# A change to a kernel

A Trainium2 kernel in raw Bass. Each change is traced through the code before it is run; then its result is given, and at the end why.

## The inputs

The reference program's inputs, by name, type and shape:

~~~text
L0_attn_x: float32 [2, 1024, 128]
L0_attn_Wq: float32 [128, 128]
L0_attn_Wk: float32 [128, 128]
L0_attn_Wv: float32 [128, 128]
L0_attn_Wo: float32 [128, 128]
L0_attn_W_down_kv: float32 [128, 32]
L0_attn_W_up_k: float32 [32, 128]
L0_attn_W_up_v: float32 [32, 128]
L0_ffn_router_w: float32 [128, 8]
L0_ffn_w1: float32 [8, 128, 512]
L0_ffn_w2: float32 [8, 512, 128]
L1_attn_attn_norm_w: float32 [128]
L1_attn_Wq: float32 [128, 1024]
L1_attn_Wk: float32 [128, 1024]
L1_attn_Wv: float32 [128, 1024]
L1_attn_Wo: float32 [1024, 128]
L1_attn_attn_out_norm_w: float32 [128]
L1_attn_mlp_norm_w: float32 [128]
L1_attn_Wgate: float32 [128, 512]
L1_attn_Wup: float32 [128, 512]
L1_attn_Wdown: float32 [512, 128]
L1_ffn_router_w: float32 [8, 128]
L1_ffn_wg: float32 [8, 128, 512]
L1_ffn_wu: float32 [8, 128, 512]
L1_ffn_wd: float32 [8, 512, 128]
~~~

## The kernel

This version passes the check below. Parts that the changes do not touch are left out, as marked.

~~~python
from contextlib import ExitStack
import numpy as np
import concourse.bass as bass
from concourse import mybir
ALU = mybir.AluOpType
ACT = mybir.ActivationFunctionType
AX = mybir.AxisListType.X
F32 = mybir.dt.float32
BF16 = mybir.dt.bfloat16
I32 = mybir.dt.int32
P = 128
B, S, D = 2, 1024, 128
T = B * S
NT = T // P
# ... lines 15 to 17 left out
GH = 4
NG = B * H0 // GH
LAT = 32
SCALE0 = 1.0 / (np.sqrt(np.float32(D)) + np.float32(1e-8))
# ... lines 22 to 26 left out
TWO_ONES = float(np.array([0x3F803F80], np.uint32).view(np.float32)[0])
def load_stack(sp, dram, stack, group, half, loaded):
    for a in range(NPART):
        sp.dma_start(stack[a * NPART * HD:(a + 1) * NPART * HD, half, 0, :, :],
                     dram["parts"][0, half, group, a, :, :, :].unsqueeze(0).to_broadcast([NPART, HD, GH, S])
                     ).then_inc(loaded, 16)
    keys = dram["parts"][1, half, group, :, :, :, :].rearrange("k r h t -> (k r) h t")
    sp.dma_start(stack[0:KR, half, 1, :, :], keys.unsqueeze(0).to_broadcast([NPART, NPART * HD, GH, S])).then_inc(loaded, 16)
def host_constants():
    i = np.arange(S, dtype=np.float32)
    p = np.arange(P)
    c = np.float32(-DECAY)
    ramp = np.stack([np.exp(c * i), np.exp(-c * i)]).astype(np.float32)
    u = np.arange(2 * S - P)[None, :] - (S - P) - p[:, None]
    bound = (np.float32(CLAMP) * np.exp(-c * u.astype(np.float32))).astype(np.float32)
    rest = np.where(u > 0, np.exp(2 * c * u.astype(np.float32)), 1.0).astype(np.float32)
    ident = np.eye(P, dtype=np.float32)
    before = (p[:, None] < p[None, :]).astype(np.float32)
# ... lines 45 to 51 stand in the diff
    }
def attention_setup(nc, mem, dram, io):
    with ExitStack() as ctx:
        sb, ps, sem = tools(nc, ctx)
        wq, wk, wv = (sb(n, [P, D]) for n in ("wq", "wk", "wv"))
        wd, wu = sb("wd", [P, LAT]), sb("wu", [LAT, 2, D])
        wkv, wkv_t, l_t = sb("wkv", [P, D]), sb("wkv_t", [P, D]), sb("l_t", [LAT, P])
        w_qk, w_val = sb("w_qk", [P, 2, D]), sb("w_val", [P, D])
# ... lines 60 to 65 left out
        bank = [ps(f"setup{i}", [P, 512]) for i in range(8)]
# ... lines 67 to 76 left out
        block = ctx.enter_context(nc.Block())
# ... lines 78 to 140 left out
        def _(act):
# ... lines 142 to 146 left out
            for c in range(4):
                act.wait_ge(transposed, c + 1)
                act.copy(x_t[:, c * 512:(c + 1) * 512], bank[c][:, :]).then_inc(x_copied, 1)
# ... lines 150 to 154 left out
            def first_part(n):
                act.wait_ge(scaled, 2 * n + 2)
                act.copy(parts[:, n, 0, :], full[:, n % 2, :]).then_inc(part0, 1)
            def second_part(n):
                act.wait_ge(left1, n + 1)
                act.copy(parts[:, n, 1, :], left[:, n % 2, :]).then_inc(part1, 1)
# ... lines 161 to 164 left out
            for t in range(NT):
                if t % 4 == 0:
                    act.wait_ge(valued, t // 4 + 1)
                last = act.copy(
# ... lines 169 to 180 left out
        def _(pool):
            pool.memset(stack0[64:96, :, 1, :, :].bitcast(F32), TWO_ONES).then_inc(rows_set, 1)
        @block.vector
        def _(dve):
            dve.memset(ones[:, :], 1.0).then_inc(ones_in, 1)
            dve.wait_ge(weights_in, 6 * 16)
            dve.tensor_tensor(wkv[:, :], wk[:, :], wv[:, :], ALU.add).then_inc(kv_summed, 1)
# ... lines 188 to 232 left out
            dve.tensor_scalar(mem["clamps"][:, :], limits[:, 0:1], -1.0, 1.0, ALU.mult, ALU.add).then_inc(judged, 1)
def tools(nc, ctx, last=False):
# ... lines 235 to 241 left out
    def sb(name, shape, dt=F32):
        return ctx.enter_context(nc.sbuf_tensor(f"{name}_{stage}", shape, dt))
    def ps(name, shape, dt=F32):
        return ctx.enter_context(nc.psum_tensor(f"{name}_{stage}", shape, dt))
    def sem(name):
        taken.append(ctx.enter_context(nc.semaphore(f"{name}_{stage}")))
        return taken[-1]
# ... lines 249 to 260 left out
def attention_scores(nc, mem, dram):
    with ExitStack() as ctx:
        sb, ps, sem = tools(nc, ctx)
        NU = SB * GH + SB // 2
        HALF = S // 2
# ... lines 266 to 285 left out
        stacks_in = [[sem(f"stacks_in{half}_{i}") for i in range(3)] for half in range(2)]
# ... lines 287 to 292 left out
        weighted, o_copied, o_turned, o_inv, o_done = sem("weighted"), sem("o_copied"), sem("o_turned"), sem("o_inv"), sem("o_done")
        block = ctx.enter_context(nc.Block())
# ... lines 295 to 298 left out
        unit_at = {u: n for n, u in enumerate(units)}
        def first(g):
# ... lines 301 to 310 left out
        for n, (kind, tile, h) in enumerate(units):
# ... lines 312 to 319 left out
        def merge(begin, early):
# ... lines 321 to 323 left out
            for n, step in enumerate(steps):
# ... lines 325 to 332 left out
        orders = {(begin, early): merge(begin, early) for begin in (0, EARLY) for early in (0, EARLY)}
        finish_at = {key: key[0] + sum(kind == "row" for kind, _, _ in order[:order.index(("turn", 0, 0))])
                     for key, order in orders.items()}
        product_order = [(kind, tile) for kind, tile, half in schedule + tail if kind == "late" or (kind == "weigh" and half == 1)]
# ... lines 337 to 347 left out
        def _(sp):
            with sp.If(sp.value_load(mem["clamps"][0:1, 0:1], min_val=0, max_val=1) == 0):
                def load(g):
                    for half in range(2):
                        load_half(g, half)
                def load_half(g, half):
                    load_stack(sp, dram, stack[g.third], g.n, half, stacks_in[half][g.third])
                def store_neg(g):
                    sp.wait_ge(neg_copied, g.n + 1)
                    for half in range(2):
                        sp.dma_start(stack[g.third][KR:KR + NPART, half, 0, :, :].rearrange("k h (t c) -> k (h t) c", c=P),
# ... lines 359 to 379 left out
        def _(pe):
            with pe.If(pe.value_load(mem["clamps"][0:1, 0:1], min_val=0, max_val=1) == 0):
                def row_unit(g, n):
                    tile, h, part = n // (2 * GH), n // 2 % GH, n % 2
                    if n == 0:
                        pe.wait_ge(stacks_in[0][g.third], (g.round + (g.third != 0)) * LOADS * 16)
                        if not first(g):
                            pe.wait_ge(neg_copied, g.n)
                    if not (first(g) and n < 2):
                        pe.wait_ge(row_done, g.n * NA + n - 1)
                    pe.matmul(row[:, n % 2, :], stack[g.third][0:KR, 0, 0, h, tile * P:(tile + 1) * P],
                              stack[g.third][0:KR, 0, 1, h, part * HALF:(part + 1) * HALF],
                              start=True, stop=True).then_inc(row_ready, 1)
                def wide_row_unit(n):
# ... lines 394 to 396 left out
                    for part in range(2):
# ... lines 398 to 405 left out
                def column_unit(g, n):
# ... lines 407 to 413 left out
                    if kind == "tile":
                        at = tile * P
# ... lines 416 to 420 left out
                    else:
                        for c in range(2 * GH):
                            at, hh = (2 * tile + c // GH) * P, c % GH
# ... lines 424 to 426 left out
                def weigh(g, tile, part):
                    if tile == 0 and part == 0:
                        pe.wait_ge(v_staged, g.n + 1)
                        if not first(g):
                            pe.wait_ge(o_done, g.n)
# ... lines 432 to 482 left out
        def _(act):
            with act.If(act.value_load(mem["clamps"][0:1, 0:1], min_val=0, max_val=1) == 0):
                def finish(g):
# ... lines 486 to 488 left out
                    act.copy(o_t[:, :], out_ps[:, :]).then_inc(o_copied, 1)
# ... lines 490 to 509 left out
        def _(pool):
            with pool.If(pool.value_load(mem["clamps"][0:1, 0:1], min_val=0, max_val=1) == 0):
# ... lines 512 to 516 left out
                def body(g, nxt, before, after, begin, early):
# ... lines 518 to 522 left out
                    for n, (kind, tile, h) in enumerate(units):
                        if kind == "tile" and h == GH - 1:
                            at = tile * P
# ... lines 526 to 545 left out
        def _(dve):
            with dve.If(dve.value_load(mem["clamps"][0:1, 0:1], min_val=0, max_val=1) == 0):
                def row_unit(g, n):
                    tile, h, part = n // (2 * GH), n // 2 % GH, n % 2
                    dve.wait_ge(row_ready, g.n * NA + n + 1)
                    at = S - P - tile * P + part * HALF
                    dve.sem_inc(dve_passed, 1)
                    dve.tensor_tensor_reduce(junk[:, n % 2, :], row[:, n % 2, :], rest[:, at:at + HALF], 1.0, LOWEST,
                                             ALU.mult, ALU.max, top[:, 0, h, tile, part:part + 1]).then_inc(row_done, 1)
# ... lines 555 to 581 left out
                def finish(g):
                    dve.wait_ge(o_turned, g.n + 1)
                    out = out_ps[:, :].rearrange("p (t h r) -> p t h r", t=SB, h=GH)
                    if not first(g):
                        dve.wait_ge(o_done, g.n)
                    dve.reciprocal(recip[:, :, :], out[:, :, :, HD]).then_inc(o_inv, 1)
                    dve.wait_ge(o_inv, g.n + 1)
                    dve.tensor_tensor(o_src[:, g.n, :, :].rearrange("p t (h r) -> p t h r", r=HD), out[:, :, :, 0:HD],
                                      recip[:, :, :].unsqueeze(3).to_broadcast([P, SB, GH, HD]), ALU.mult).then_inc(o_done, 1)
# ... lines 591 to 609 left out
def attention_general(nc, mem, dram, io):
    with ExitStack() as ctx:
        sb, ps, sem = tools(nc, ctx)
# ... lines 613 to 618 left out
        loaded, tables, set_up, scored, steps, maxed, exped, turned, t_copied, weighted, done = (
            sem(n) for n in ("loaded", "tables", "set_up", "scored", "steps", "maxed", "exped", "turned", "t_copied",
# ... lines 621 to 623 left out
        block = ctx.enter_context(nc.Block())
# ... lines 625 to 639 left out
        def _(sp):
            with general(sp):
                sp.dma_start(bound[:, :], io["c_bound"]).then_inc(tables, 16)
                sp.wait_ge(tables, 16)
                with sp.Fori(0, NG) as g:
                  with sp.Fori(0, GH) as h:
                    hold(sp, done, g * (GH * SB) + h * SB + 1)
                    for a in range(NPART):
                        sp.dma_start(queries[a * NPART * HD:(a + 1) * NPART * HD, :],
                                     parts[0, 0, g, a, :, h, :].unsqueeze(0).to_broadcast([NPART, HD, S])).then_inc(loaded, 16)
                    sp.dma_start(keys[0:KR, :], parts[1, 0, g, :, :, h, :].rearrange("k r t -> (k r) t")
                                 .unsqueeze(0).to_broadcast([NPART, NPART * HD, S])).then_inc(loaded, 16)
# ... lines 652 to 674 left out
        def _(act):
            def body(g, h, shift, n):
                hold(act, maxed, n + 1)
                act.activation(prob[:, :], clean[:, :], ACT.Exp, bias=neg[:, 0:1], accum_out=denom[:, 0:1]).then_inc(exped, 1)
            with general(act):
                head_tiles(act, body)
        @block.vector
        def _(dve):
            def body(g, h, shift, n):
# ... lines 684 to 689 left out
                def at(table):
                    return table[:, bass.ds(shift * P, S)]
                dve.tensor_copy(clean[:, :], at(low)).then_inc(steps, 1)
# ... lines 693 to 706 left out
            with general(dve):
                dve.wait_ge(tables, 16)
                dve.tensor_scalar(low[:, :], bound[:, :], -1.0, None, ALU.mult).then_inc(set_up, 1)
                dve.wait_ge(set_up, 1)
# ... lines 711 to 723 left out
def attention_output(nc, mem, io):
    with ExitStack() as ctx:
        sb, ps, sem = tools(nc, ctx)
# ... lines 727 to 730 left out
        loaded, turned, copied, projected, added = (sem(n) for n in ("wo_in", "turned", "copied", "projected", "added"))
        stat_steps = sem("stat_steps")
        ident, o_src, x, y = mem["ident"], mem["o_src"], mem["x_tok"], mem["y"]
        block = ctx.enter_context(nc.Block())
        @block.sync
        def _(sp):
            sp.dma_start(wo[:, :], io["L0_attn_Wo"]).then_inc(loaded, 16)
            load_expert_weights(sp, mem, io, 0)
            sp.wait_ge(loaded, 16)
        @block.tensor
        def _(pe):
            pe.wait_ge(loaded, 16)
            for c in range(NT // 4 + 1):
                if c < NT // 4:
                    pe.wait_ge(ordered, c + 1)
                    if c >= 2:
                        pe.wait_ge(copied, c - 1)
                    for k in range(4):
                        last = pe.transpose(turned_ps[c % 2][:, k * P:(k + 1) * P], o_tok[:, 4 * c + k, :], ident[:, :])
                    last.then_inc(turned, 1)
                if c:
                    n = c - 1
                    pe.wait_ge(copied, n + 1)
                    if n >= 2:
                        pe.wait_ge(added, n - 1)
                    for k in range(4):
                        last = pe.matmul(out_ps[n % 2][:, k * P:(k + 1) * P], a_t[:, n % 2, k * P:(k + 1) * P],
                                         wo[:, :], start=True, stop=True)
                    last.then_inc(projected, 1)
        @block.scalar
        def _(act):
            for c in range(NT // 4):
                act.wait_ge(turned, c + 1)
                if c >= 2:
                    act.wait_ge(projected, c - 1)
                act.copy(a_t[:, c % 2, :], turned_ps[c % 2][:, :]).then_inc(copied, 1)
        @block.vector
        def _(dve):
            for c in range(NT // 4):
                b, t = 4 * c // SB, 4 * c % SB
                dve.tensor_copy(o_tok[:, 4 * c:4 * c + 4, :].rearrange("p t (g r) -> p g t r", r=GH * HD),
                                o_src[:, b * (NG // B):(b + 1) * (NG // B), t:t + 4, :]).then_inc(ordered, 1)
            step = Steps(dve, stat_steps)
            for c in range(NT // 4):
                dve.wait_ge(projected, c + 1)
                dve.tensor_tensor(y[:, 4 * c:4 * c + 4, :], x[:, 4 * c:4 * c + 4, :],
                                  out_ps[c % 2][:, :].rearrange("p (t d) -> p t d", d=D), ALU.add).then_inc(added, 1)
                dve.wait_ge(added, c + 1)
                statistics(dve, mem, step, range(4 * c, 4 * c + 4))
def layer_norm(nc, mem, out=None, io=None, weight=None):
    with ExitStack() as ctx:
        sb, ps, sem = tools(nc, ctx)
        mv = mem["mv"]
        var, std, inv = sb("var", [P, NT]), sb("std", [P, NT]), sb("inv", [P, NT])
        bank = [ps(f"norm_ps{i}", [P, 512]) for i in range(4)]
# ... lines 786 to 794 left out
        block = ctx.enter_context(nc.Block())
        @block.vector
        def _(dve):
            step = Steps(dve, steps)
            dve.tensor_scalar(var[:, :], mv[:, :, 1], EPS, None, ALU.add).then_inc(var_in, 1)
            dve.wait_ge(std_in, 1)
            step(dve.reciprocal(inv[:, :], std[:, :]))
            if weight is not None:
                step(dve.tensor_tensor(square[:, :], inv[:, :], inv[:, :], ALU.mult))
                step(dve.tensor_tensor(square[:, :], square[:, :], mv[:, :, 1], ALU.mult))
                dve.tensor_scalar(mean[:, :], square[:, :], EPS, None, ALU.add).then_inc(var_in, 1)
# ... lines 806 to 817 left out
        def _(act):
            act.wait_ge(var_in, 1)
            act.activation(std[:, :], var[:, :], ACT.Sqrt).then_inc(std_in, 1)
            if weight is not None:
                act.wait_ge(var_in, 2)
                act.activation(std2[:, :], mean[:, :], ACT.Sqrt).then_inc(std_in, 1)
            if out is None:
                for c in range(NT // 4):
                    act.wait_ge(turned, c + 1)
                    act.copy(target[:, c * 512:(c + 1) * 512], bank[c][:, :]).then_inc(copied, 1)
        if out is None:
            @block.tensor
            def _(pe):
                for t in range(NT):
                    pe.wait_ge(ready, t + 1)
                    last = pe.transpose(bank[t // 4][:, t % 4 * P:t % 4 * P + P], to_turn[:, t, :], ident[:, :])
                    if t % 4 == 3:
                        last.then_inc(turned, 1)
        if out is not None or weight is not None:
            @block.sync
            def _(sp):
                if weight is not None:
                    sp.dma_start(w_row[:, :], io[weight].rearrange("(a d) -> a d", a=1).to_broadcast([P, D])).then_inc(w_in, 16)
                    sp.wait_ge(w_in, 16)
                    return
                for c in range(4):
                    sp.wait_ge(normed, NT // 4 * (c + 1))
                    sp.dma_start(out.rearrange("b (t p) d -> p (b t) d", p=P)[:, 4 * c:4 * c + 4, :],
                                 x[:, 4 * c:4 * c + 4, :]).then_inc(stored, 16)
                sp.wait_ge(stored, 64)
# ... lines 848 to 852 left out
def route(nc, mem, io, layer):
# ... lines 854 to 857 left out
    with ExitStack() as ctx:
        sb, ps, sem = tools(nc, ctx)
# ... lines 860 to 863 left out
        before, ones = sb("before", [P, P], BF16), sb("ones", [P, P], BF16)
# ... lines 865 to 872 left out
        slot, own, is_kept, at, out_at = (sb(n, [P, NT]) for n in ("slot", "own", "is_kept", "at", "out_at"))
# ... lines 874 to 886 left out
        loaded, zeroed, set_up, routed, steps, exp_in, exped = (
# ... lines 888 to 893 left out
        block = ctx.enter_context(nc.Block())
        @block.sync
        def _(sp):
            sp.dma_start(before_f[:, :], io["c_before"]).then_inc(loaded, 16)
            sp.dma_start(order[:, :], io["c_order"]).then_inc(loaded, 16)
            sp.dma_start(number[:, :], io["c_number"]).then_inc(loaded, 16)
            sp.dma_start(token[:, :], io["c_token"]).then_inc(loaded, 16)
            if layer == 0:
                sp.dma_start(router[:, :], io["L0_ffn_router_w"]).then_inc(loaded, 16)
            else:
                sp.dma_start(router_e[:, :], io["L1_ffn_router_w"]).then_inc(loaded, 16)
            sp.wait_ge(set_up, 2)
            for r in range(0, rows, 4 * P):
                sp.dma_start(table[r:r + 4 * P, :].rearrange("(p k) d -> p k d", k=4), empty[:, :, :]).then_inc(zeroed, 16)
            for r in range(0, K * T, 4 * P):
                sp.dma_start(mem[f"results{layer}"][r:r + 4 * P, :].rearrange("(p k) d -> p k d", k=4),
                             empty[:, :, 0:D]).then_inc(cleared, 16)
            sp.wait_ge(zeroed, 16 * (rows // (4 * P)))
            sp.wait_ge(cleared, 16 * (K * T // (4 * P)))
        @block.tensor
        def _(pe):
            pe.wait_ge(loaded, 80)
# ... lines 916 to 934 left out
        def _(act):
            act.wait_ge(exp_in, 1)
            act.activation(e_x[:, :, :], left[:, :, :], ACT.Exp).then_inc(exped, 1)
            for k in range(K):
                act.copy(rows_x[k][:, :, 0:D], x[:, :, :]).then_inc(numbered, 1)
        def wide(a):
            return a.unsqueeze(2).to_broadcast([P, NT, E])
        def tiles(a):
            return a.unsqueeze(1).to_broadcast([P, NT, E])
        @block.vector
        def _(dve):
            step = Steps(dve, steps)
            dve.wait_ge(loaded, 80)
# ... lines 948 to 950 left out
            dve.memset(empty[:, :, 0:D], 0.0).then_inc(set_up, 1)
            dve.memset(empty[:, :, D:RW].bitcast(I32), 4 * T).then_inc(set_up, 1)
# ... lines 953 to 958 left out
            step(dve.tensor_reduce(denom[:, :], e_x[:, :, :], AX, ALU.add), dve.tensor_reduce(mx[:, :], e_x[:, :, :], AX, ALU.max))
# ... lines 960 to 967 left out
            if layer == 1:
                step(dve.scalar_tensor_tensor(left[:, :, :], pick[0][:, :, :], -2.0, e_x[:, :, :], ALU.mult, ALU.add))
# ... lines 970 to 972 left out
                step(dve.tensor_tensor(denom[:, :], prob1[:, :], prob2[:, :], ALU.add))
                step(dve.tensor_scalar(denom[:, :], denom[:, :], 1e-6, None, ALU.add))
# ... lines 975 to 977 left out
                step(dve.tensor_tensor(prod[:, :, :], pick[0][:, :, :], wide(prob1[:, :]), ALU.mult),
                     dve.tensor_tensor(left[:, :, :], pick[1][:, :, :], wide(prob2[:, :]), ALU.mult),
                     dve.tensor_tensor(same[:, :, :], pick[0][:, :, :], pick[1][:, :, :], ALU.add))
                step(dve.tensor_tensor(weight[:, :, :], prod[:, :, :], left[:, :, :], ALU.add))
                step(dve.scalar_tensor_tensor(weight[:, :, :], same[:, :, :], -1.0, weight[:, :, :], ALU.add, ALU.add))
                step(dve.memset(found[:, :], 0))
                for n in range(BITS // 2):
# ... lines 985 to 987 left out
                    step(dve.tensor_tensor(
                        reach[:, :, :, :], weight[:, :, :].unsqueeze(1).to_broadcast([P, 3, NT, E]),
                        cand[:, :, :].bitcast(F32).unsqueeze(2).to_broadcast([P, 3, NT, E]), ALU.is_ge))
                    with nc.allow_low_precision(reason="counts up to NT are exact"):
                        dve.tensor_reduce(counts[:, :, :], reach[:, :, :, :].rearrange("p c t e -> p c e t"),
                                          AX, ALU.add).then_inc(count_in, 1)
# ... lines 994 to 996 left out
                    with nc.allow_low_precision(reason="up to three times a power of two is exact"):
                        step(dve.tensor_reduce(added[:, :], holds[:, :, :].rearrange("p c e -> p e c"), AX, ALU.add))
# ... lines 999 to 1002 left out
                with nc.allow_low_precision(reason="counts up to NT are exact"):
                    dve.tensor_reduce(count[:, :], above[:, :, :].rearrange("p t e -> p e t"), AX, ALU.add).then_inc(count_in, 1)
                dve.wait_ge(count_out, BITS // 2 + 1)
                step(dve.tensor_scalar(room[:, :], count_ps[:, 0, :], -1.0, float(cap), ALU.mult, ALU.add))
            else:
                step(dve.tensor_copy(picked_b[:, :, :], pick[0][:, :, :]))
            def earlier(n):
# ... lines 1010 to 1013 left out
                while d < NT:
                    step(dve.tensor_tensor(b[:, d:NT, :], a[:, d:NT, :], a[:, 0:NT - d, :], ALU.add),
                         dve.tensor_copy(b[:, 0:d, :], a[:, 0:d, :]))
                    a, b, d = b, a, 2 * d
                step(dve.tensor_tensor(place[:, :, :], a[:, :, :], place_ps[:, :, :], ALU.add))
            earlier(0)
            if layer == 1:
                step(dve.tensor_tensor(fit[:, :, :], place[:, :, :], tiles(room[:, :]), ALU.is_lt))
                step(dve.tensor_tensor(fit[:, :, :], fit[:, :, :], picked_b[:, :, :], ALU.mult))
                step(dve.tensor_tensor(kept[:, :, :], fit[:, :, :], above[:, :, :], ALU.add))
                step(dve.tensor_copy(picked_b[:, :, :], kept[:, :, :]))
                earlier(1)
            for k in range(K):
                step(dve.tensor_tensor(prod[:, :, :], pick[k][:, :, :], place[:, :, :], ALU.mult))
                step(dve.tensor_reduce(slot[:, :], prod[:, :, :], AX, ALU.add))
                step(dve.tensor_tensor(prod[:, :, :], pick[k][:, :, :], tiles(number[:, :]), ALU.mult))
                step(dve.tensor_reduce(own[:, :], prod[:, :, :], AX, ALU.add))
                if layer == 0:
                    step(dve.tensor_scalar(is_kept[:, :], slot[:, :], float(cap), None, ALU.is_lt))
                else:
                    step(dve.tensor_tensor(prod[:, :, :], pick[k][:, :, :], kept[:, :, :], ALU.mult))
                    step(dve.tensor_reduce(is_kept[:, :], prod[:, :, :], AX, ALU.add))
                step(dve.tensor_scalar(slot[:, :], slot[:, :], float(cap - 1), None, ALU.min))
                step(dve.scalar_tensor_tensor(at[:, :], own[:, :], float(cap), slot[:, :], ALU.mult, ALU.add))
                step(dve.tensor_scalar(out_at[:, :], is_kept[:, :], -far, far, ALU.mult, ALU.add))
                step(dve.tensor_tensor(out_at[:, :], out_at[:, :], at[:, :], ALU.add))
                step(dve.tensor_copy(out_index[k][:, :], out_at[:, :]),
                     dve.tensor_scalar(rows_x[k][:, :, D].bitcast(I32), token[:, :], k * T, None, ALU.add),
# ... lines 1042 to 1044 left out
        def _(pool):
            pool.wait_ge(zeroed, 16 * (rows // (4 * P)))
            for k in range(K):
                pool.wait_ge(index_in, k + 1)
                pool.wait_ge(numbered, k + 1)
                for t in range(NT):
                    pool.indirect_dma_start(table[:, :], bass.IndirectOffsetOnAxis(out_index[k][:, t:t + 1], 0),
                                            rows_x[k][:, t, :], None, bounds_check=rows - 1, oob_is_err=False).then_inc(sent, 16)
            pool.wait_ge(sent, 16 * NT * K)
# ... lines 1054 to 1056 left out
def load_expert_weights(sp, mem, io, layer):
    names = expert_names(layer)
    up, down, loaded = mem["up_w"], mem["down_w"], mem[f"weights_in{layer}"]
    for j, name in enumerate(names[:-1]):
        sp.dma_start(up[:, j, :, :], io[f"L{layer}_ffn_{name}"].rearrange("e d f -> d e f")).then_inc(loaded, 16)
    sp.dma_start(down[:, :, :], io[f"L{layer}_ffn_{names[-1]}"].rearrange("e (c p) d -> p (e c) d", p=P)).then_inc(loaded, 16)
def experts(nc, mem, io, layer):
# ... lines 1064 to 1069 left out
    def pieces(e):
        at = e * cap
        while at < (e + 1) * cap:
            end = min((at // P + 1) * P, (e + 1) * cap)
            yield at // P, at % P, at % P + end - at
            at = end
    with ExitStack() as ctx:
        sb, ps, sem = tools(nc, ctx)
# ... lines 1078 to 1090 left out
        block = ctx.enter_context(nc.Block())
        @block.sync
        def _(sp):
            for c in range(chunks):
                sp.dma_start(rows_in[:, 4 * c:4 * c + 4, :],
                             table[4 * c * P:(4 * c + 4) * P, :].rearrange("(k p) d -> p k d", p=P)).then_inc(r_in[c], 16)
            if layer == 0:
                load_linear_weights(sp, mem, io)
            for c in range(chunks):
                sp.wait_ge(r_in[c], 16)
        @block.gpsimd
        def _(pool):
            for t in range(tiles):
                pool.wait_ge(out_in, ((t + 1) * P - 1) // cap + 1)
                pool.wait_ge(r_in[t // 4], 16)
                pool.indirect_dma_start(results[:, :], bass.IndirectOffsetOnAxis(rows_in[:, t, D:RW].bitcast(I32), 0),
                                        rows_out[:, t, :], None, bounds_check=K * T - 1, oob_is_err=False
                                        ).then_inc(mem[f"returned{layer}"], 16)
            pool.wait_ge(mem[f"returned{layer}"], 16 * tiles)
        @block.tensor
        def _(pe):
# ... lines 1112 to 1128 left out
            def down(e, k):
                found = list(pieces(e))
                if k < len(found):
                    tile, a, b = found[k]
                    at = tile * P + a - e * cap
# ... lines 1134 to 1137 left out
                    for c in range(FC):
                        last = pe.matmul(down_ps[e % 2][a:b, k, :], hidden[e % 2][:, c, at:at + b - a],
# ... lines 1140 to 1155 left out
        def _(act):
            for n in range(E * FC):
                e, c = n // FC, n % FC
                act.wait_ge(upped, n + 1)
                if layer == 0:
                    if c == 0 and e >= 2:
                        act.wait_ge(downed, e - 1)
                    act.activation(hidden[e % 2][:, c, :], up_ps[n % 2][0][:, 0:cap], ACT.Gelu_apprx_tanh).then_inc(h_in, 1)
                else:
                    if n >= 2:
                        act.wait_ge(h_in, n - 1)
                    act.activation(acted[:, n % 2, :], up_ps[n % 2][0][:, 0:cap], ACT.Silu).then_inc(acted_in, 1)
        @block.vector
        def _(dve):
# ... lines 1170 to 1180 left out
            def results_out(e):
                dve.wait_ge(downed, e + 1)
                for k, (tile, a, b) in enumerate(pieces(e)):
# ... lines 1184 to 1194 left out
def combine(nc, mem, io, layer):
    K = 1 + layer
    with ExitStack() as ctx:
        sb, ps, sem = tools(nc, ctx)
        got = [sb(f"got{k}", [P, NT, D]) for k in range(K)]
        loaded = [sem(f"got_in{c}") for c in range(NT // 4)]
# ... lines 1201 to 1203 left out
        block = ctx.enter_context(nc.Block())
        @block.sync
        def _(sp):
            for c in range(NT // 4):
                for k in range(K):
                    rows = mem[f"results{layer}"][k * T + 4 * c * P:k * T + (4 * c + 4) * P, :]
                    sp.dma_start(got[k][:, 4 * c:4 * c + 4, :], rows.rearrange("(t p) d -> p t d", p=P)).then_inc(loaded[c], 16)
        @block.vector
        def _(dve):
            if folding:
                scale_output_weights(dve, mem, folding)
            step = Steps(dve, stat_steps)
            for c in range(NT // 4):
                dve.wait_ge(loaded[c], K * 16)
                for k in range(K):
                    for t in range(4 * c, 4 * c + 4):
                        last = dve.scalar_tensor_tensor(y[:, t, :], got[k][:, t, :], gate[:, k, t:t + 1],
                                                        (x, y)[k][:, t, :], ALU.mult, ALU.add)
                    last.then_inc(summed, 1)
                    dve.wait_ge(summed, K * c + k + 1)
                statistics(dve, mem, step, range(4 * c, 4 * c + 4))
        if folding:
            @block.tensor
            def _(pe):
                fold_weights_products(pe, mem, folding)
            @block.scalar
            def _(act):
# ... lines 1231 to 1236 stand in the diff
        w_row = sb("w_row", [P, D])
        square, mean, std, inv = (sb(n, [P, NT]) for n in ("square", "mean", "std", "inv"))
        bank = [ps(f"rms_ps{i}", [P, 512]) for i in range(4)]
        loaded, steps, var_in, std_in, normed, turned, copied = (
            sem(n) for n in ("rms_loaded", "rms_steps", "rms_var", "rms_std", "rms_normed", "rms_turned", "rms_copied"))
        y, h_tok, h_t, ident, mv = mem["y"], mem["h_tok"], mem["h_t"], mem["ident"], mem["mv"]
        block = ctx.enter_context(nc.Block())
        @block.sync
        def _(sp):
            sp.dma_start(w_row[:, :], io[weight].rearrange("(a d) -> a d", a=1).to_broadcast([P, D])).then_inc(loaded, 16)
            sp.wait_ge(loaded, 16)
        @block.vector
        def _(dve):
            step = Steps(dve, steps)
            step(dve.tensor_tensor(square[:, :], mv[:, :, 0], mv[:, :, 0], ALU.mult))
            step(dve.tensor_scalar(square[:, :], square[:, :], EPS, None, ALU.add))
            dve.tensor_tensor(mean[:, :], square[:, :], mv[:, :, 1], ALU.add).then_inc(var_in, 1)
            dve.wait_ge(std_in, 1)
            step(dve.reciprocal(inv[:, :], std[:, :]))
            dve.wait_ge(loaded, 16)
            for t in range(NT):
                dve.scalar_tensor_tensor(h_tok[:, t, :], y[:, t, :], inv[:, t:t + 1], w_row[:, :],
                                         ALU.mult, ALU.mult).then_inc(normed, 1)
        @block.scalar
        def _(act):
            act.wait_ge(var_in, 1)
            act.activation(std[:, :], mean[:, :], ACT.Sqrt).then_inc(std_in, 1)
            for c in range(NT // 4):
                act.wait_ge(turned, c + 1)
                act.copy(h_t[:, c * 512:(c + 1) * 512], bank[c][:, :]).then_inc(copied, 1)
        @block.tensor
        def _(pe):
            for t in range(NT):
                pe.wait_ge(normed, t + 1)
                last = pe.transpose(bank[t // 4][:, t % 4 * P:t % 4 * P + P], h_tok[:, t, :], ident[:, :])
                if t % 4 == 3:
                    last.then_inc(turned, 1)
def load_linear_weights(sp, mem, io):
    loaded = mem["linear_in"]
    for n in "qkv":
        sp.dma_start(mem[f"w_{n}"][:, :, :], io["L1_attn_W" + n].rearrange("d (h e) -> d h e", h=H1)).then_inc(loaded, 16)
    sp.dma_start(mem["w_o"][:, :, :], io["L1_attn_Wo"].rearrange("(h e) d -> e h d", h=H1)).then_inc(loaded, 16)
    sp.dma_start(mem["norm_w"][:, :], io["L1_attn_attn_out_norm_w"].rearrange("(d a) -> d a", a=1)).then_inc(loaded, 16)
# ... lines 1280 to 1289 left out
def fold_weights_products(pe, mem, fold):
    turn_ps, fold_ps, turned_w = fold["turn_ps"], fold["fold_ps"], fold["turned_w"]
    pe.wait_ge(mem["linear_in"], 80)
    for h in range(H1 + 1):
        if h < H1:
            if h >= 2:
                pe.wait_ge(fold["t_copied"], h - 1)
            for k, n in enumerate("qkv"):
# ... lines 1298 to 1308 left out
def fold_weights_copies(act, mem, fold):
    a_w, vm_w = mem["a_w"], mem["vm_w"]
    for h in range(H1 + 1):
        if h < H1:
            act.wait_ge(fold["turned"], h + 1)
            if h >= 2:
                act.wait_ge(fold["folded"], h - 1)
            act.copy(fold["turned_w"][:, h % 2, :, :], fold["turn_ps"][h % 2][:, :, :]).then_inc(fold["t_copied"], 1)
        if h:
            g = h - 1
            act.wait_ge(fold["folded"], g + 1)
            act.copy(a_w[:, g, :], fold["fold_ps"][g % 2][:, 0, :])
            act.copy(vm_w[:, g, 0:D], mem["w_v"][:, g, :])
            act.copy(vm_w[:, g, D:2 * D], fold["fold_ps"][g % 2][:, 1, :]).then_inc(fold["f_copied"], 1)
# ... lines 1323 to 1342 stand in the diff
            sem(n) for n in ("la_o", "squared", "la_steps", "root_in", "root_out", "la_scaled", "y_in"))
        x, y, h_t, h_tok, a_w, vm_w = (mem[n] for n in ("x_tok", "y", "h_t", "h_tok", "a_w", "vm_w"))
        block = ctx.enter_context(nc.Block())
        HH = H1 // 2
        STEPS = 6
        def summed_at(n):
            return n * STEPS + 1
        @block.sync
        def _(sp):
            sp.dma_start(causal[:, :], io["c_causal"]).then_inc(loaded, 16)
            sp.dma_start(mem["w_gate"][:, :], io["L1_attn_Wgate"]).then_inc(mem["mlp_in"], 16)
            sp.dma_start(mem["w_up"][:, :], io["L1_attn_Wup"]).then_inc(mem["mlp_in"], 16)
# ... lines 1355 to 1368 stand in the diff
                for h in range(H1):
                    if h % HH == 0 and n:
                        pe.wait_ge(m_copied, 2 * (n - 1) + h // HH + 1)
                    last = pe.matmul(work[h // HH][:, h % HH, :], a_w[:, h, :], h_t[:, n * P:(n + 1) * P], start=True, stop=True)
# ... lines 1373 to 1405 stand in the diff
                    last = pe.matmul(outs[h // 2][:, h % 2, :], mixed[:, h, :], vm_w[:, h, :], start=True, stop=True)
                if half == 1:
                    last.then_inc(o_done, 1)
            for n in range(NT):
                queries(n)
                if n:
                    project(n - 1, 0)
                attend(n)
                if n:
                    project(n - 1, 1)
                gather(n)
                mix(n)
            project(NT - 1, 0)
            project(NT - 1, 1)
        @block.scalar
        def _(act):
            def root(n):
                act.wait_ge(root_in, n + 1)
                act.activation(std[:, n % 2, :], mean[:, n % 2, :], ACT.Sqrt).then_inc(root_out, 1)
            for n in range(NT):
# ... lines 1426 to 1432 stand in the diff
                    if n > 1:
                        act.wait_ge(steps, summed_at(n - 2))
                    for k in range(4):
                        last = act.activation(squares[:, 2 * k:2 * k + 2, :], outs[k][:, :, 0:D], ACT.Square)
                    last.then_inc(squared, 1)
                for half in range(2):
# ... lines 1439 to 1445 stand in the diff
            act.wait_ge(steps, summed_at(NT - 2))
            for k in range(4):
                last = act.activation(squares[:, 2 * k:2 * k + 2, :], outs[k][:, :, 0:D], ACT.Square)
            last.then_inc(squared, 1)
            root(NT - 1)
        @block.vector
        def _(dve):
# ... lines 1453 to 1473 stand in the diff
                dve.tensor_scalar(mean[:, n % 2, :], mean[:, n % 2, :], 1.0 / P, EPS, ALU.mult, ALU.add).then_inc(root_in, 1)
                dve.wait_ge(root_out, n + 1)
                step(dve.reciprocal(inv[:, n % 2, :], std[:, n % 2, :]))
                for k in range(4):
                    last = dve.tensor_tensor(heads[:, 2 * k:2 * k + 2, :], outs[k][:, :, D:2 * D],
                                             inv[:, n % 2, 2 * k:2 * k + 2].unsqueeze(2).to_broadcast([P, 2, D]), ALU.mult)
                last.then_inc(scaled, 1)
                dve.wait_ge(scaled, n + 1)
                step(dve.tensor_reduce(total[:, :], heads[:, :, :].rearrange("p h d -> p d h"), AX, ALU.add))
                step(dve.tensor_tensor(y[:, n, :], total[:, :], x[:, n, :], ALU.add))
                statistics(dve, mem, step, [n])
            for n in range(NT):
                mask(n)
                add_up(n)
# ... lines 1488 to 1490 left out
def gated_mlp(nc, mem, io):
    FC = F0 // P
    with ExitStack() as ctx:
        sb, ps, sem = tools(nc, ctx)
# ... lines 1495 to 1500 left out
        x, y, h_t = mem["x_tok"], mem["y"], mem["h_t"]
        around = sem("m_around")
        block = ctx.enter_context(nc.Block())
        NB = T // 512
        @block.tensor
        def _(pe):
# ... lines 1507 to 1516 left out
            for b in range(NB):
                for c in range(FC):
# ... lines 1519 to 1521 left out
                    for j, w in enumerate((w_gate, w_up)):
                        last = pe.matmul(up_ps[n % 2][j][:, :], w[:, c * P:(c + 1) * P], h_t[:, b * 512:(b + 1) * 512],
# ... lines 1524 to 1529 left out
        def _(act):
            for n in range(NB * FC):
                act.wait_ge(upped, n + 1)
                if n >= 2:
                    act.wait_ge(h_in, n - 1)
                act.activation(acted[:, n % 2, :], up_ps[n % 2][0][:, :], ACT.Silu).then_inc(acted_in, 1)
        @block.vector
        def _(dve):
            step = Steps(dve, stat_steps)
            dve.tensor_tensor(y[:, :, :], y[:, :, :], x[:, :, :], ALU.add).then_inc(around, 1)
            dve.wait_ge(around, 1)
            for b in range(NB + 1):
                if b < NB:
                    for c in range(FC):
                        n = b * FC + c
                        dve.wait_ge(acted_in, n + 1)
                        if b >= 2:
                            dve.wait_ge(downed, b - 1)
                        dve.tensor_tensor(hidden[:, b % 2, c, :], acted[:, n % 2, :], up_ps[n % 2][1][:, :], ALU.mult).then_inc(h_in, 1)
                if b:
                    dve.wait_ge(downed, b)
                    dve.tensor_tensor(y[:, 4 * b - 4:4 * b, :], y[:, 4 * b - 4:4 * b, :], down_ps[(b - 1) % 2][:, :, :], ALU.add).then_inc(added, 1)
                    dve.wait_ge(added, b)
                    statistics(dve, mem, step, range(4 * b - 4, 4 * b))
def two_layers(nc, io, out):
    with ExitStack() as ctx:
        sb, ps, sem = tools(nc, ctx, last=True)
# ... lines 1557 to 1572 left out
        mem.update(stats=sb("stats", [P, NT, 6]), mv=sb("mv", [P, NT, 2]))
        with ExitStack() as layer:
            sb, ps, sem = tools(nc, layer)
            mem.update(v_src=sb("v_src", [P, NG, SB, 32]), o_src=sb("o_src", [P, NG, SB, 32]), rest=sb("rest", [P, 2 * S - P]))
            with ExitStack() as scores:
                sb0, _, _ = tools(nc, scores)
# ... lines 1579 to 1583 left out
            mem.update({f"w_{n}": sb(f"w_{n}", [P, H1, P]) for n in "qkvo"}, norm_w=sb("norm_w", [P, 1]))
# ... lines 1585 to 1588 left out
            mem.update(a_w=sb("a_w", [P, H1, D]), vm_w=sb("vm_w", [P, H1, 2 * D]))
            combine(nc, mem, io, 0)
            mem.update(h_tok=sb("h_tok", [P, NT, D]), h_t=sb("h_t", [P, T]))
# ... lines 1592 to 1603 left out
def kernel(**inputs):
# ... lines 1605 to 1614 left out
    out = nc.dram_tensor("out_0_dram", (B, S, D), _mybir.dt.float32, kind="ExternalOutput").ap()
# ... lines 1616 to 1618 left out
~~~

## The check

Each version is built for the chip and then run in the instruction-level simulator with its race detector on. The run must end, and the outputs must be finite and agree with the reference within bounds. A version can fail by a data race, a semaphore race, a deadlock, NaN or inf, wrong values, a read of memory that it has not written, or a refusal by the build. The simulator fills memory that was never written with NaN and refuses most reads of bytes that still belong to an earlier tile.

## Change 1, to the kernel above

~~~diff
--- before.py
+++ after.py
@@ -45,7 +45,7 @@
     return {
         "c_ramp": np.ascontiguousarray(np.broadcast_to(ramp[None], (P, 2, S))),
         "c_bound": bound, "c_rest": rest, "c_ident": ident, "c_before": before,
-        "c_causal": (p[:, None] <= p[None, :]).astype(np.float32),
+        "c_causal": (p[:, None] % HC <= np.arange(HC)[None, :]).astype(np.float32),
         "c_order": np.ascontiguousarray(np.broadcast_to(np.arange(E, 0, -1, dtype=np.float32), (P, E))),
         "c_token": (np.arange(NT, dtype=np.int32)[None, :] * P + p[:, None].astype(np.int32)),
         "c_number": np.ascontiguousarray(np.broadcast_to(np.arange(E, dtype=np.float32), (P, E))),
@@ -1231,6 +1231,7 @@
                 fold_weights_copies(act, mem, folding)
 H1 = 8
 NC1 = S // P
+HC = P // 2
 def rms_norm(nc, mem, io, weight):
     with ExitStack() as ctx:
         sb, ps, sem = tools(nc, ctx)
@@ -1323,20 +1324,19 @@
 def linear_attention(nc, mem, io):
     with ExitStack() as ctx:
         sb, ps, sem = tools(nc, ctx)
-        chunk_t = [sb(f"chunk_t{i}", [P, P]) for i in range(2)]
-        chunk_k = [sb(f"chunk_k{i}", [P, D]) for i in range(2)]
         sums = [sb(f"sums{i}", [P, D]) for i in range(2)]
+        sums_half = sb("sums_half", [P, D])
         query = sb("query", [P, H1, P])
-        scores = sb("scores", [P, H1, P])
+        scores = sb("scores", [P, H1, HC])
         mixed = sb("mixed", [P, H1, P])
-        causal = sb("causal", [P, P])
+        causal = sb("causal", [P, HC])
         squares = sb("squares", [P, H1, D])
         mean, std, inv = sb("o_mean", [P, 2, H1]), sb("o_std", [P, 2, H1]), sb("o_inv", [P, 2, H1])
         heads = sb("heads", [P, H1, D])
         total = sb("heads_sum", [P, D])
         work = [ps(f"work{i}", [P, 4, P]) for i in range(4)]
         outs = [ps(f"outs{i}", [P, 2, 2 * D]) for i in range(4)]
-        loaded, set_up, staged = sem("la_loaded"), sem("la_set"), sem("staged")
+        loaded = sem("la_loaded")
         q_done, q_copied, s_done, s_copied = sem("q_done"), sem("q_copied"), sem("s_done"), sem("s_copied")
         m_done, m_copied, g_done, g_copied = sem("m_done"), sem("m_copied"), sem("g_done"), sem("g_copied")
         o_done, squared, steps, root_in, root_out, scaled, y_in = (
@@ -1355,14 +1355,6 @@
             sp.dma_start(mem["w_down"][:, :, :], io["L1_attn_Wdown"].rearrange("(c p) d -> p c d", p=P)).then_inc(mem["mlp_in"], 16)
             load_expert_weights(sp, mem, io, 1)
             sp.wait_ge(loaded, 16)
-        @block.gpsimd
-        def _(pool):
-            for n in range(NT):
-                c = n % 2
-                if n >= 2:
-                    pool.wait_ge(o_done, n - 1)
-                pool.tensor_copy(chunk_t[c][:, :], h_t[:, n * P:(n + 1) * P]).then_inc(staged, 1)
-                pool.tensor_copy(chunk_k[c][:, :], h_tok[:, n, :]).then_inc(staged, 1)
         @block.tensor
         def _(pe):
             def queries(n):
@@ -1373,33 +1365,34 @@
                     if h % HH == HH - 1:
                         last.then_inc(q_done, 1)
             def attend(n):
-                c = n % 2
-                pe.wait_ge(staged, 2 * n + 2)
-                for half in range(2):
-                    pe.wait_ge(q_copied, 2 * n + half + 1)
-                    if n:
-                        pe.wait_ge(g_copied, n)
-                    pe.matmul(work[2 + half][:, :, :], chunk_t[c][:, :], query[:, half * HH:(half + 1) * HH, :],
-                              start=True, stop=True).then_inc(s_done, 1)
+                pe.wait_ge(q_copied, 2 * n + 2)
+                for part in range(2):
+                    at = n * P + part * HC
+                    last = pe.matmul(work[2][part * HC:(part + 1) * HC, :, :].rearrange("p a (b q) -> p (a b) q", q=HC),
+                                     h_t[:, at:at + HC], query[:, :, part * HC:(part + 1) * HC], start=True, stop=True)
+                last.then_inc(s_done, 1)
+            def gather(n):
+                if n:
+                    pe.wait_ge(g_copied, 2 * n)
+                pe.matmul(work[3][:, 0, :], h_tok[0:HC, n, :], h_tok[0:HC, n, :], start=True, stop=True).then_inc(g_done, 1)
+                pe.matmul(work[3][:, 1, :], h_tok[:, n, :], h_tok[:, n, :], start=True, stop=True).then_inc(g_done, 1)
             def mix(n):
-                c = n % 2
-                for half in range(2):
-                    pe.wait_ge(s_copied, 2 * n + half + 1)
-                    first = n % NC1 == 0
-                    last = pe.matmul(work[half][:, :, :], chunk_k[c][:, :], scores[:, half * HH:(half + 1) * HH, :],
-                                     start=True, stop=first)
-                    if not first:
-                        pe.wait_ge(g_copied, n)
-                        last = pe.matmul(work[half][:, :, :], sums[(n - 1) % 2][:, :], query[:, half * HH:(half + 1) * HH, :],
-                                         start=False, stop=True)
-                    last.then_inc(m_done, 1)
-            def gather(n):
-                pe.wait_ge(s_copied, 2 * n + 1)
-                pe.matmul(work[2][:, 0, :], chunk_k[n % 2][:, :], chunk_k[n % 2][:, :], start=True, stop=True).then_inc(g_done, 1)
+                pe.wait_ge(s_copied, n + 1)
+                first = n % NC1 == 0
+                into = [work[part][:, :, :].rearrange("p a (b q) -> p (a b) q", q=HC) for part in range(2)]
+                for part in range(2):
+                    last = pe.matmul(into[part], h_tok[part * HC:(part + 1) * HC, n, :],
+                                     scores[part * HC:(part + 1) * HC, :, :], start=True, stop=(first and part == 0))
+                    if first and part == 0:
+                        last.then_inc(m_done, 1)
+                if not first:
+                    pe.matmul(into[0], sums[(n - 1) % 2][:, :], query[:, :, 0:HC], start=False, stop=True).then_inc(m_done, 1)
+                pe.wait_ge(g_copied, 2 * n + 1)
+                pe.matmul(into[1], sums_half[:, :], query[:, :, HC:P], start=False, stop=True).then_inc(m_done, 1)
             def project(n, half):
                 for h in range(half * HH, (half + 1) * HH):
                     if h % HH == 0:
-                        pe.wait_ge(m_copied, 2 * n + h // HH + 1)
+                        pe.wait_ge(m_copied, 2 * n + 2)
                         if n and half == 0:
                             pe.wait_ge(scaled, n)
                             pe.wait_ge(squared, n)
@@ -1426,7 +1419,7 @@
                 for half in range(2):
                     act.wait_ge(q_done, 2 * n + half + 1)
                     if n:
-                        act.wait_ge(m_done, 2 * (n - 1) + half + 1)
+                        act.wait_ge(m_done, 2 * n)
                     act.copy(query[:, half * HH:(half + 1) * HH, :], work[half][:, :, :]).then_inc(q_copied, 1)
                 if n:
                     act.wait_ge(o_done, n)
@@ -1439,7 +1432,8 @@
                     act.wait_ge(m_done, 2 * n + half + 1)
                     if n:
                         act.wait_ge(o_done, n)
-                    act.copy(mixed[:, half * HH:(half + 1) * HH, :], work[half][:, :, :]).then_inc(m_copied, 1)
+                    act.copy(mixed[:, :, half * HC:(half + 1) * HC],
+                             work[half][:, :, :].rearrange("p a (b q) -> p (a b) q", q=HC)).then_inc(m_copied, 1)
                     if n and half == 0:
                         root(n - 1)
             act.wait_ge(o_done, NT)
@@ -1453,21 +1447,21 @@
             step = Steps(dve, steps)
             dve.wait_ge(loaded, 16)
             def mask(n):
-                for half in range(2):
-                    dve.wait_ge(s_done, 2 * n + half + 1)
-                    if n:
-                        dve.wait_ge(m_done, 2 * (n - 1) + half + 1)
-                    dve.tensor_tensor(scores[:, half * HH:(half + 1) * HH, :], work[2 + half][:, :, :],
-                                      causal[:, :].unsqueeze(1).to_broadcast([P, HH, P]), ALU.mult).then_inc(s_copied, 1)
-            def add_up(n):
-                dve.wait_ge(g_done, n + 1)
+                dve.wait_ge(s_done, n + 1)
                 if n:
                     dve.wait_ge(m_done, 2 * n)
-                if n % NC1 == 0:
-                    dve.tensor_copy(sums[n % 2][:, :], work[2][:, 0, :]).then_inc(g_copied, 1)
-                else:
-                    dve.wait_ge(g_copied, n)
-                    dve.tensor_tensor(sums[n % 2][:, :], sums[(n - 1) % 2][:, :], work[2][:, 0, :], ALU.add).then_inc(g_copied, 1)
+                dve.tensor_tensor(scores[:, :, :], work[2][:, :, :].rearrange("p a (b q) -> p (a b) q", q=HC),
+                                  causal[:, :].unsqueeze(1).to_broadcast([P, H1, HC]), ALU.mult).then_inc(s_copied, 1)
+            def add_up(n):
+                if n:
+                    dve.wait_ge(m_done, 2 * n)
+                    dve.wait_ge(g_copied, 2 * n)
+                for part, into in enumerate((sums_half, sums[n % 2])):
+                    dve.wait_ge(g_done, 2 * n + part + 1)
+                    if n % NC1 == 0:
+                        dve.tensor_copy(into[:, :], work[3][:, part, :]).then_inc(g_copied, 1)
+                    else:
+                        dve.tensor_tensor(into[:, :], sums[(n - 1) % 2][:, :], work[3][:, part, :], ALU.add).then_inc(g_copied, 1)
             def finish(n):
                 dve.wait_ge(squared, n + 1)
                 step(dve.tensor_reduce(mean[:, n % 2, :], squares[:, :, :], AX, ALU.add))
~~~

### Trace

1. The hunks in order.
 - `c_causal` becomes [128, 64], with p % 64 <= j.
 - `HC = 64` is added at module level.
 - In `linear_attention`, `chunk_t`, `chunk_k`, `set_up` and `staged` go. `sums_half` [P, D] arrives, and `scores` and `causal` shrink to 64 columns.
 - The gpsimd block goes.
 - `attend` writes only `work[2]`, in two partition halves, with one `s_done`.
 - `gather` writes `work[3][:, 0, :]` and `work[3][:, 1, :]`, with one `g_done` each.
 - `mix` writes `work[0]` and `work[1]` per query half. `project` waits for `2 * n + 2`.
 - ACT: the query copy waits `m_done >= 2 * n`, and the mixed copies use query halves.
 - DVE: `mask` is one op, and `add_up` makes two results per tile.

2. Constants and sizes. `HC` is read inside `host_constants` only when that is called, after the module is loaded. `causal[:, :]` is [128, 64], matching the new array; the DRAM declaration is left out. SBUF use falls: the two `chunk_t` and two `chunk_k` tiles are 2048 bytes per partition, `scores` loses 2048 and `causal` 256, while `sums_half` adds 512. Space closes.

3. Removed pool block. Who writes what PE now reads? `h_t` is written by ACT and `h_tok` by DVE in `layer_norm`, an earlier block, and `queries` already read `h_t` directly. Every wait on `staged` was in the old `attend` and is gone. Printed lines of this stage do not rewrite either tile. This closes.

4. `attend`. For part 1 of n = 3, `at` = 448. The stationary operand is [128, 64], the moving operand `query[:, :, 64:128]` is [128, 8, 64], or 512 columns, and the output is partitions 64..127 of one 2 KiB bank. The view `p a (b q) -> p (a b) q` merges strides 128 and 64 into 8 steps of 64. The start partition 64 is a legal column tile. Both matmuls start a group, but in quadrants 0-1 and 2-3, and the Trainium skill's PSUM page says the clearing is per bank and quadrant. Could it overwrite `work[2]` while `mask(n-1)` reads it? `mix(n-1)` waited `s_copied >= n`, the increment of that read, earlier on PE. Closed by `pe.wait_ge(s_copied, n + 1)`.

5. `mask`. `s_done` gains 1 per tile: 1 at n = 0, 16 at n = 15, as waited. `scores` is overwritten after `m_done >= 2n`, that is after both halves of `mix(n-1)`. Output, PSUM input and broadcast are all [128, 8, 64]. Only one input is in PSUM. The mask itself: key row p of part 1 holds key 64 + p % 64 and column j holds query 64 + j, so p % 64 <= j is causal. Closed.

6. `mix`, n = 0. Part 0 goes into `work[0]`, start and stop, and `m_done` becomes 1. Part 1 goes into `work[1]` with stop=False. After `g_copied >= 1`, `sums_half` times the second query half is added, and `m_done` becomes 2. n = 3: both intra products, then `sums[0]` into `work[0]` (`m_done` 7), then `g_copied >= 7`, then `sums_half` into `work[1]` (`m_done` 8). n = 8 restarts as n = 0 does, with `sums_half` a copy of the first half alone, which is right for a new sequence. The two open groups are in different banks. The 64-row tiles at rows 0 and 64 write different banks; the later writes to each bank use the full array, and matmuls complete in order. Is `sums[(n-1) % 2]` complete? `gather(n)` waited `g_copied >= 2n` before `mix(n)`. Closed.

7. `work[0]` and `work[1]` reuse. `attend(n)` waits `q_copied >= 2n + 2`, so both query copies have left the banks before `mix(n)`. `queries(n)` waits for `m_copied` `2n - 1` then `2n`, one per bank. The ACT read of `work[0]` after `m_done >= 2n + 1` runs beside PE writes to `work[1]` only. Query is overwritten after `m_done >= 2n`, so `mix(n-1)` has finished with all of it.

8. `project` now needs both query halves of `mixed`, hence `m_copied >= 2n + 2`. Does that make a cycle? For tile 1 it needs 4. The second copy of tile 1 follows `root(0)`, which needs `finish(0)`; the lines placing `finish` are left out. However, `queries(2)` already waits for 4 before `project(1, 0)`, in the old version also, so the wait adds no edge there. The last `project(15, 0)` waits 32. ACT reaches it after `root(14)`, which comes from work on tile 14 that PE has issued, while `project(15, 1)` formerly waited for 32 too. `project(15, 0)` gives nothing that `root(14)` needs: it gates only `o_done` 16. Closed.

9. `add_up` state. `sums_half` and `sums[n % 2]` are overwritten after `m_done >= 2n`, when `mix(n-1)` has read both `sums_half` and `sums[n % 2]` (as (n-2) % 2). `g_copied >= 2n` covers the earlier `sums`. n = 3: DVE waits `g_done` 7, then 8. n = 15: 31, 32, and PE gives 32 in all. Values and counts agree. No wait cycle: `gather(n)` needs only `g_copied` 2n.

10. `work[3]` itself, by bank. `ps(f"work{i}", [P, 4, P])` is 4 * 128 * 4 = 2048 bytes, one bank. PE issues
 `pe.matmul(work[3][:, 0, :], h_tok[0:HC, n, :], ...).then_inc(g_done, 1)` and directly after
 `pe.matmul(work[3][:, 1, :], h_tok[:, n, :], ...).then_inc(g_done, 1)`.
 DVE in part 0 waits `dve.wait_ge(g_done, 2 * n + part + 1)`, that is 2n + 1, and reads `work[3][:, 0, :]`. Can the second matmul still be writing? Its completion makes `g_done` 2n + 2, for which DVE waits only in part 1. PE waits for nothing between the two. So the read of columns 0..127 and the write of columns 128..255, both over all 128 partitions, have no order. The bytes are disjoint, but the Trainium skill's PSUM page says that a TensorE write and a VectorE read in one bank and quadrant collide even at disjoint columns, and that the guard must be by bank and quadrant.

11. Does some other wait order them? At n = 3, DVE passes `mask(3)`, `m_done >= 6` and `g_copied >= 6`, all given before `gather(3)`. PE meanwhile does `project(2, 1)`, four matmuls, before `gather(3)`, so DVE may well be parked on `g_done >= 7` when the first product completes, with the second right behind it. At n = 0 the `mask(0)` op may last long enough to hide the overlap, but no edge forces this. The old code had one `g_done` and one product, in `work[2]`, so this exposure is new. Other printed signals, such as `if t % 4 == 3: last.then_inc(turned, 1)`, come after the last write into their bank.

12. Reverse direction: `gather(n + 1)` waits `g_copied >= 2n + 2`, after both reads. Closed. The second start clears only written bits, so product 0 keeps its data and values stay right.

13. Weighing. Sizes, operands, values, semaphore counts and progress all close. What remains is the unordered PE write and DVE read in bank `work[3]`, open in every tile from the first. If bank sharing is judged by bank, the fault is a bank conflict; if only bytes are compared, the version would get through, since the columns are disjoint. The check counts a PSUM bank conflict among the data races, so the forecast is a data race at `work[3]` between the second `gather` matmul and the first read of `add_up`.

Verdict before the run: it fails with a data race (chance of passing: 34 in 100).

### Result

The version failed with a data race.

~~~text
PsumBankConflict: PSUM bank conflict (core 0): DVE READ(work3_7419) and the earlier PE WRITE(work3_7419) both use PSUM bank 3, partitions 0-31, and nothing orders them: the earlier instruction is PE instruction #2602 and engine DVE is only synchronized with PE instructions through #2601.
Prior Instruction I-7445 :  PE Matmult out=[dt.float32@work3_7419_set+128:[[512, 128], [1, 128]]] in=[dt.float32@h_tok_50_set:[[2048, 128], [1, 128]], dt.float32@h_tok_50_set:[[2048, 128], [1, 128]]] start_tensor_calc=True stop_tensor_calc=True tile_size=(128, 128) tile_position=(0, 0)  update:S[g_done_7419]++1
Current Instruction I-8293 : DVE TensorCopy wait:S[g_done_7419]>=1 out=[dt.float32@sums_half_7419_set:[[128, 128], [1, 128]]] in=[dt.float32@work3_7419_set:[[512, 128], [1, 128]]]  update:S[g_copied_7419]++1
~~~

## Trying a fix

Step 10 found it: PE #2602 is the second `gather` product at `work3`+128, while the DVE TensorCopy into `sums_half` waited only for `g_done` >= 1, reaching #2601. Both reads must wait for both products. Printed reads of other shared banks already wait for the last write.

~~~diff
--- before.py
+++ after.py
@@ -1458,5 +1458,5 @@
                     dve.wait_ge(g_copied, 2 * n)
                 for part, into in enumerate((sums_half, sums[n % 2])):
-                    dve.wait_ge(g_done, 2 * n + part + 1)
+                    dve.wait_ge(g_done, 2 * n + 2)
                     if n % NC1 == 0:
                         dve.tensor_copy(into[:, :], work[3][:, part, :]).then_inc(g_copied, 1)
~~~

Each read of `work[3]` now follows both products, and `gather(n + 1)` already waits for both reads. PE waits for nothing between its two `g_done` increments, so no cycle arises; counts end at 32 as before. Memory use is unchanged. The remaining risk is a fault later in the stage that this early stop hid, such as in the two-part `mix` or its row tiles; the traced waits there look complete. Chance of passing: 88 in 100.

The patched version passed the check.

The run confirms that both reads of `work[3]` are now ordered after both products; the patched version was not run on a chip. The patch cures the fault and gives up only the overlap of the first read with the second product. The first try's "Printed reads of other shared banks already wait for the last write" rests partly on left-out lines, such as those that raise `transposed`. Its "Both reads must wait for both products" is stricter than the rule: the second product could instead have waited for the first read.

## Why change 1 failed

The deciding rule, from the Trainium skill's PSUM page, is that ordering is owed per bank and quadrant, not per byte. Before the change, one product in `work[2]` with one `g_done` left no second write to miss. A run on a chip would meet the fault whenever the first read and the second product overlap: that page measured `PSUM_COLLISION` at disjoint columns, with colliding reads mostly returning wrong data. This kernel was not run on a chip.

The trace in hindsight. Steps 10 and 11 decided it, and both hold. The message settles the doubt left in step 13, since the checker judges by bank and not by byte. It also shows the report arising at tile 0, where step 11 said a long `mask(0)` might hide the overlap but "no edge forces this". Step 2 left the DRAM declaration unseen, and step 8 the placing of `finish`; the verdict rested on neither. The trace named no second fault, and the patched version's run showed none.

To carry over. When a change packs two matmul outputs into one PSUM bank, check that each access by another engine is ordered, before or after, against every write into the same bank and quadrant, not just against the write of the columns it uses.
